# Set-up phase reordered: three-engine ring clear, split weight loads, earlier index load, and relocated set-up waits and operand splits

A Trainium2 kernel in raw Bass, reviewed for correctness before it was run.

## The reference

~~~python
import numpy as np
import jax
import jax.numpy as jnp
def _softmax(x, axis=-1):
    return jax.nn.softmax(x, axis=axis)
def _gelu(x):
    return jax.nn.gelu(x, approximate=True)
def _silu(x):
    return jax.nn.silu(x)
def _sigmoid(x):
    return jax.nn.sigmoid(x)
def _layernorm(x, axis=-1, eps=1e-05):
    m = jnp.mean(x, axis=axis, keepdims=True)
    v = jnp.var(x, axis=axis, keepdims=True)
    return (x - m) / jnp.sqrt(v + eps)
def _scatter_add(tgt, idx, src, axis=0):
    return tgt.at[idx].add(src)
def _segment_sum(src, seg, n):
    return jax.ops.segment_sum(src, seg, n)
kernel_name = 'mk_gnn_resnorm_d1_gnn_r8_1375a5'
def setup_inputs(seed: int=0):
    np.random.seed(seed)
    _w = jnp.asarray
    def _rec_inputs():
        import jax
        import jax.numpy as jnp
        _gk = jax.random.key(seed)
        x = -0.000202 + 1 * jax.random.normal(jax.random.fold_in(_gk, 1), (6250, 128), jnp.float32)
        _s = jax.random.randint(jax.random.fold_in(_gk, 2), (50000,), 0, 6250, jnp.int32)
        _d = jax.random.randint(jax.random.fold_in(_gk, 3), (50000,), 0, 6250, jnp.int32)
        _loop = jnp.arange(6250, dtype=jnp.int32)
        src = jnp.concatenate([_s, _d, _loop])
        dst = jnp.concatenate([_d, _s, _loop])
        _o = jnp.argsort(dst, stable=True)
        src = src[_o]
        dst = dst[_o]
        edge_type_40 = jax.random.randint(jax.random.fold_in(_gk, 13), (106250,), 0, 40, jnp.int32)
        return (x, src, dst, edge_type_40)
    x, src, dst, edge_type_40 = _rec_inputs()
    def _L0_gnn_setup():
        import jax, jax.numpy as jnp
        import numpy as np
        N, E, D, R = (6250, 200000, 128, 40)
        DIFFUSION_STEPS = 1
        key = jax.random.key(seed)
        ks = jax.random.split(key, 8)
        return {'h': jax.random.normal(ks[0], (N, D), dtype=jnp.float32), 'rFeatures': jax.random.normal(ks[1], (R, D), dtype=jnp.float32), 'relation_weights': jax.random.normal(ks[2], (R, D, D), dtype=jnp.float32) * (1.0 / np.sqrt(D)), 'loop_weight': jax.random.normal(ks[3], (D, D), dtype=jnp.float32) * (1.0 / np.sqrt(D)), 'norm': jax.random.uniform(ks[4], (N, 1), dtype=jnp.float32), 'edge_src': jax.random.randint(ks[5], (E,), 0, N, dtype=jnp.int32), 'edge_dst': jax.random.randint(ks[6], (E,), 0, N, dtype=jnp.int32), 'edge_type': jax.random.randint(ks[7], (E,), 0, R, dtype=jnp.int32)}
    _L0_gnn_all = _L0_gnn_setup()
    _L0_gnn_in = {k: v for k, v in _L0_gnn_all.items() if k in ('rFeatures', 'relation_weights', 'loop_weight')}
    del _L0_gnn_all
    return {'x': x, 'src': src, 'dst': dst, 'edge_type_40': edge_type_40, 'L0_gnn_rFeatures': _L0_gnn_in['rFeatures'], 'L0_gnn_relation_weights': _L0_gnn_in['relation_weights'], 'L0_gnn_loop_weight': _L0_gnn_in['loop_weight']}
def reference(x, src, dst, edge_type_40, L0_gnn_rFeatures, L0_gnn_relation_weights, L0_gnn_loop_weight):
    import jax
    import jax.numpy as jnp
    def _L0_gnn_ref(h, rFeatures, relation_weights, loop_weight, norm, edge_src, edge_dst, edge_type):
        import jax, jax.numpy as jnp
        import numpy as np
        N, E, D, R = (6250, 200000, 128, 40)
        DIFFUSION_STEPS = 1
        n, d = h.shape
        r = relation_weights.shape[0]
        seg = edge_dst.astype(jnp.int32) * r + edge_type.astype(jnp.int32)
        for _ in range(DIFFUSION_STEPS):
            S = jax.ops.segment_sum(h[edge_src], seg, num_segments=n * r).reshape(n, r, d)
            cnt = jax.ops.segment_sum(jnp.ones(edge_src.shape, h.dtype), seg, num_segments=n * r).reshape(n, r)
            agg = jnp.einsum('nrd,rdf->nf', S, relation_weights) + cnt @ rFeatures
            h = agg * norm
        h = jax.nn.relu(h + h @ loop_weight)
        return h
    deg = jnp.maximum(jax.ops.segment_sum(jnp.ones(dst.shape, jnp.float32), dst, num_segments=6250), 1.0)
    deg_isqrt = deg ** (-0.5)
    x = _layernorm(x + _L0_gnn_ref(x, L0_gnn_rFeatures, L0_gnn_relation_weights, L0_gnn_loop_weight, deg_isqrt[:, None], src, dst, edge_type_40), axis=-1)
    return x
_drawn_inputs = setup_inputs
def setup_inputs(seed=0):
    import zlib
    import numpy as np
    out = dict(_drawn_inputs(seed))
    spreads = {}
    factors = {}
    for name, (base, spread) in spreads.items():
        noise = np.random.default_rng([zlib.crc32(name.encode()), seed]).standard_normal(out[name].shape)
        drawn = base * np.exp(spread * noise) if base else spread * noise
        out[name] = jnp.asarray(drawn.astype(out[name].dtype))
    for name, factor in factors.items():
        out[name] = (out[name] * factor).astype(out[name].dtype)
    return out
~~~

## The kernel before

This version passed the check below.

~~~python
from contextlib import ExitStack
import concourse.bass as bass
from concourse import mybir
ALU = mybir.AluOpType
AX = mybir.AxisListType
F32 = mybir.dt.float32
BF16 = mybir.dt.bfloat16
FP16 = mybir.dt.float16
I32 = mybir.dt.int32
F32R = mybir.dt.float32r
P = 128
N, E, D, R = 6250, 106250, 128, 40
EPS = 1e-05
BANK = 512
BLOCK = P
BLOCKS = -(-N // BLOCK)
LAST_ROWS = N - (BLOCKS - 1) * BLOCK
TPB = 17
TILES = BLOCKS * TPB
FULL = E // P
REST = E - FULL * P
assert TILES * P >= E
WIN = 12
COLS = R + 1
SEGS = 5
SEG = BLOCK + WIN
AHEAD = 5
COLS_T = TILES + TPB
POS = 20
POS_LOAD = 4
ROUND_SHIFT = 10
ROUND_MULT = -(-(1 << ROUND_SHIFT) // SEGS)
assert all(b * ROUND_MULT >> ROUND_SHIFT == b // SEGS for b in range(BLOCKS + 1))
HOTS = 9
HALF = 8
HALVES = [range(0, HALF), range(HALF, TPB)]
BANKS = 6
REUSE = 5
assert AHEAD >= REUSE
PAIR = 2
assert HALF % PAIR == 0
SUMS_FROM = 4
SUMS_LATE = 4
LN_STEPS = 10
CHECKS = 6
ACT_CLEARS = 3
G_NODES = 448
G_CHUNKS = BLOCKS * BLOCK // G_NODES
G_RELS = 4
G_GROUPS = R // G_RELS
G_SETUP = 2
G_STEPS = 3 + R + 3 * G_CHUNKS
assert G_CHUNKS * G_NODES == BLOCKS * BLOCK and G_GROUPS * G_RELS == R
ROWS = 50
XP = N // ROWS
CHUNK = 10
CHUNKS = ROWS // CHUNK
PARTS = 2
def bank_of(k):
    return k % BANKS
assert all(bank_of(k) != bank_of(n % TPB) for k in range(TPB) for n in range(k + 1, k + REUSE))
def hot_of(k):
    return HOTS - 1 if k == TPB - 1 else k % (HOTS - 1)
def build(nc, x, src_main, src_rest, dst_main, dst_rest, type_main, type_rest, r_features, relation_w, loop_w, out):
    with ExitStack() as ctx:
        def sb(name, shape, dt):
            return ctx.enter_context(nc.sbuf_tensor(name, shape, dt))
        def psum(name, shape, dt=F32):
            return ctx.enter_context(nc.psum_tensor(name, shape, dt))
        def sem(name):
            return ctx.enter_context(nc.semaphore(name))
        x_parts = nc.dram_tensor("x_parts", [N, PARTS * D], F32, kind="Internal").ap()
        w = sb("w", [P, COLS, D], F32)
        loop = sb("loop", [P, D], F32)
        ident = sb("ident", [P, P], F32)
        ones = sb("ones", [P, P], F32)
        src = sb("src", [P, COLS_T], I32)
        dst_f = sb("dst_f", [P, COLS_T], F32)
        typ_f = sb("typ_f", [P, COLS_T], F32)
        rel_f = sb("rel_f", [P, COLS_T], F32)
        key_f = sb("key_f", [P, COLS_T], F32)
        pos = sb("pos", [1, BLOCKS * POS], I32)
        iota = sb("iota", [P, R * WIN], FP16)
        ring = sb("ring", [P, COLS, SEGS * SEG], F32)
        flat = ring[:].rearrange("p r n -> p (r n)")
        def pieces():
            at = 0
            while True:
                cols = yield (flat[:, at - cols:at] if at else None)
                at += cols
        def in_ring():
            made = pieces()
            next(made)
            return made.send
        piece = in_ring()
        x_all = piece(ROWS * D)[0:XP]
        parts_all = piece(ROWS * PARTS * D)[0:XP].bitcast(F32R).rearrange("p (n c d) -> p n c d", c=PARTS, d=D)
        dst, typ = (piece(COLS_T).bitcast(I32) for _ in range(2))
        seg_i, off_i = (piece(COLS_T)[0:1].bitcast(I32) for _ in range(2))
        after = piece(TILES)
        whole = piece(TPB * D).rearrange("p (k d) -> p k d", d=D)
        gap = piece(TILES)[0:1]
        blk_i = piece(TILES)[0:1].bitcast(I32)
        iota_i = piece(R * WIN).bitcast(I32)
        zeros = sb("zeros", [P, COLS, WIN], F32)
        worst = sb("worst", [P, CHECKS], F32)
        broken = sb("broken", [P, CHECKS], F32)
        broken_sum = sb("broken_sum", [1, 1], F32)
        general = sb("general", [1, 4], I32)
        piece = in_ring()
        g_agg, g_cnt = piece(BLOCKS * BLOCK), piece(BLOCKS * BLOCK)
        g_rows, g_rows_t, g_msg, g_type = (piece(P) for _ in range(4))
        g_hot, g_mask, g_from = piece(G_NODES), piece(R), piece(G_CHUNKS)
        idx = [sb(f"idx{h}", [P, len(HALVES[h])], I32) for h in range(2)]
        rows = sb("rows", [P, TPB, PARTS, D], F32R)
        hot = sb("hot", [P, HOTS, R * WIN], F32R)
        hot_node = sb("hot_node", [P, TPB, WIN], BF16)
        hot_type = sb("hot_type", [P, TPB, P], BF16)
        agg_sb = sb("agg_sb", [P, BLOCK], F32)
        cnt_sb = sb("cnt_sb", [P, BLOCK], F32)
        deg = sb("deg", [P, 1], F32)
        deg_root = sb("deg_root", [P, 1], F32)
        var_eps = sb("var_eps", [P, 1], F32)
        var_root = sb("var_root", [P, 1], F32)
        norm = sb("norm", [P, 1], F32)
        h_sb = sb("h_sb", [P, D], F32)
        x_blk = sb("x_blk", [P, D], F32)
        y_sb = sb("y_sb", [P, D], F32)
        y_sum = sb("y_sum", [P, 1], F32)
        mean = sb("mean", [P, 1], F32)
        y_mid = sb("y_mid", [P, D], F32)
        y_sq = sb("y_sq", [P, D], F32)
        rstd = sb("rstd", [P, 1], F32)
        out_sb = sb("out_sb", [P, D], F32)
        banks = [psum(f"win_ps{b}", [P, BANK]) for b in range(BANKS)]
        win_ps = [b[:, 0:COLS * WIN].rearrange("p (r n) -> p r n", n=WIN) for b in banks]
        agg_ps = psum("agg_ps", [P, BLOCK])
        fin_ps = psum("fin_ps", [P, D + 1])
        g_prod_ps = banks[5]
        g_turn_ps, g_agg_ps, g_cnt_ps = (
            banks[b][:, 0:n] for b, n in ((2, P), (3, G_NODES), (4, G_NODES)))
        broken_ps = fin_ps[0:1, 0:CHECKS]
        lo_ps = banks[0:2]
        x_loaded = [sem(f"x_loaded{c}") for c in range(CHUNKS)]
        edges_loaded = sem("edges_loaded")
        w_loaded = sem("w_loaded")
        loop_loaded = sem("loop_loaded")
        loop_done = sem("loop_done")
        padded = sem("padded")
        iota_done = sem("iota_done")
        const_done = sem("const_done")
        split_act = sem("split_act")
        split_dve = sem("split_dve")
        first_high = sem("first_high")
        first_split = sem("first_split")
        parts_stored = sem("parts_stored")
        meta = sem("meta")
        lo_spread = sem("lo_spread")
        pos_ready = sem("pos_ready")
        ring_zero = sem("ring_zero")
        broken_done = sem("broken_done")
        broken_summed = sem("broken_summed")
        path_known = sem("path_known")
        g_idx = sem("g_idx")
        g_gathered = sem("g_gathered")
        g_turned = sem("g_turned")
        g_copied = sem("g_copied")
        g_products = sem("g_products")
        g_step = sem("g_step")
        g_parts = sem("g_parts")
        idx_loaded = [sem(f"idx_loaded{h}") for h in range(2)]
        gathered = [sem(f"gathered{k}") for k in range(TPB)]
        types_ready = sem("types_ready")
        hot_ready = sem("hot_ready")
        tile_done = sem("tile_done")
        copied = sem("copied")
        added = sem("added")
        merged = sem("merged")
        cleared = sem("cleared")
        sums_done = sem("sums_done")
        agg_ready = sem("agg_ready")
        fin_done = sem("fin_done")
        ln = sem("ln")
        rooted = sem("rooted")
        x_blk_loaded = sem("x_blk_loaded")
        stored = sem("stored")
        def at_least(eng, s, v):
            if not isinstance(v, int) or v > 0:
                eng.wait_ge(s, v)
        def known(i, low):
            return not isinstance(i, int) or i >= low
        def seg_start(eng, block):
            if isinstance(block, int):
                return block % SEGS * SEG
            return eng.snap((block % SEGS) * SEG, min_val=0, max_val=(SEGS - 1) * SEG)
        def clear_ring(copy, segs):
            for s in segs:
                copy(ring[:, :, s * SEG:s * SEG + WIN], zeros[:])
                ins = copy(ring[:, :, s * SEG + BLOCK:(s + 1) * SEG], zeros[:])
            ins.then_inc(ring_zero, 1)
        def window(eng, regs, i, k):
            if k % POS_LOAD == 0:
                n = min(POS_LOAD, TPB - k)
                at = i * POS + k
                eng.load(regs[k:k + n], pos[0:1, at:at + n] if isinstance(i, int) else pos[0:1, bass.ds(at, n)])
            return eng.snap(regs[k], min_val=0, max_val=SEGS * SEG - WIN)
        def path(eng, in_order, in_general):
            eng.wait_ge(path_known, 1)
            which = eng.alloc_register(f"path_{eng.engine.name}")
            eng.load(which, general[0:1, 0:1])
            with eng.If_eq(which, 0):
                in_order()
            with eng.Else():
                in_general()
        def g_tiles(tile):
            def loop_on(eng):
                tile(0)
                with eng.Fori(1, TILES) as t:
                    tile(t)
            return loop_on
        def column(t):
            return slice(t, t + 1) if isinstance(t, int) else bass.ds(t, 1)
        def nodes(c):
            return slice(c * BLOCK, (c + 1) * BLOCK) if isinstance(c, int) else bass.ds(c * BLOCK, BLOCK)
        def g_finish(eng, step):
            step(3, False, False, False, True)
            with eng.Fori(4, BLOCKS + 1) as i:
                step(i, False, False, False, True)
            for i in range(BLOCKS + 1, BLOCKS + 3):
                step(i, False, False, False, True)
        block = ctx.enter_context(nc.Block())
        @block.sync
        def _(sp):
            for h, ks in enumerate(HALVES):
                sp.dma_start(idx[h][:], src_main[:, ks[0]:ks[-1] + 1]).then_inc(idx_loaded[h], 16)
            for t, main in ((dst, dst_main), (typ, type_main), (src, src_main)):
                sp.dma_start(t[:, 0:FULL], main).then_inc(edges_loaded, 16)
            sp.wait_ge(padded, 1)
            for t, rest in ((src, src_rest), (dst, dst_rest), (typ, type_rest)):
                sp.dma_start(t[0:REST, FULL:FULL + 1], rest).then_inc(edges_loaded, 16)
            x_v = x.rearrange("(p n) d -> p n d", n=ROWS)
            for c in range(CHUNKS):
                n = slice(c * CHUNK, (c + 1) * CHUNK)
                sp.dma_start(x_all.rearrange("p (n d) -> p n d", d=D)[:, n], x_v[:, n]).then_inc(x_loaded[c], 16)
            sp.dma_start(loop[:], loop_w).then_inc(loop_loaded, 16)
            parts_v = x_parts.rearrange("(p n) c -> p n c", n=ROWS)
            for c in range(CHUNKS):
                n = slice(c * CHUNK, (c + 1) * CHUNK)
                sp.wait_ge(split_dve, c + 1)
                sp.dma_start(parts_v[:, n], parts_all[:, n].rearrange("p n c d -> p n (c d)").bitcast(F32)).then_inc(
                    parts_stored, 16)
            sp.dma_start(w[:, 0:R, :], relation_w.rearrange("r d f -> d r f")).then_inc(w_loaded, 16)
            sp.wait_ge(const_done, 1)
            sp.dma_start(w[0:R, R, :], r_features).then_inc(w_loaded, 16)
            sp.dma_start(x_blk[:], x[0:P, :]).then_inc(x_blk_loaded, 16)
            sp.wait_ge(edges_loaded, 6 * 16)
            def load_indices(i):
                for h, ks in enumerate(HALVES):
                    for k in ks:
                        sp.wait_ge(gathered[k], i * 16)
                    t = i * TPB + ks[0]
                    sp.dma_start(idx[h][:], src[:, bass.ds(t, len(ks))]).then_inc(idx_loaded[h], 16)
            def in_order():
                with sp.Fori(1, BLOCKS) as i:
                    load_indices(i)
            def g_load(t):
                if isinstance(t, int):
                    for k in HALVES[0]:
                        sp.wait_ge(gathered[k], 16)
                else:
                    sp.wait_ge(g_step, t * G_STEPS + G_SETUP)
                sp.dma_start(idx[0][:, 0:1], src[:, column(t)]).then_inc(g_idx, 16)
            path(sp, in_order, lambda: g_tiles(g_load)(sp))
        @block.gpsimd
        def _(pool):
            nc.gpsimd.memset(src[:, FULL:], 0)
            nc.gpsimd.memset(typ[:, FULL:], 0)
            nc.gpsimd.memset(dst[:, FULL:], N).then_inc(padded, 1)
            nc.gpsimd.memset(w[:, R, :], 0.0)
            nc.gpsimd.memset(ones[:], 1.0)
            nc.gpsimd.memset(ident[:], 0.0).then_inc(const_done, 1)
            nc.gpsimd.iota(iota_i, pattern=[[1, R * WIN]], base=0, channel_multiplier=0)
            nc.gpsimd.iota(blk_i, pattern=[[1, BLOCKS], [0, TPB]], base=0, channel_multiplier=0).then_inc(iota_done, 1)
            pool.wait_ge(const_done, 1)
            nc.gpsimd.affine_select(out=ident[:], in_=ident[:], compare_op=ALU.not_equal, fill=1.0, base=0,
                                    pattern=[[-1, P]], channel_multiplier=1).then_inc(const_done, 1)
            for h, ks in enumerate(HALVES):
                pool.wait_ge(idx_loaded[h], 16)
                for k in ks:
                    pool.indirect_dma_start(
                        whole[:, k], None, x,
                        bass.IndirectOffsetOnAxis(ap=idx[h][:, k - ks[0]:k - ks[0] + 1], axis=0)).then_inc(gathered[k], 16)
            nc.gpsimd.memset(hot_type[:, :, R:], 0.0).then_inc(const_done, 1)
            pool.wait_ge(const_done, 2)
            pool.wait_ge(loop_loaded, 16)
            nc.gpsimd.tensor_tensor(loop[:], loop[:], ident[:], ALU.add).then_inc(loop_done, 1)
            free = [pool.alloc_register(f"free{h}") for h in range(2)]
            def gathers(i):
                for h, ks in enumerate(HALVES):
                    pool.wait_ge(idx_loaded[h], (i + 1) * 16)
                    pool.wait_ge(tile_done, free[h])
                    pool.reg_add(free[1 - h], free[h], len(HALVES[1 - h]))
                    for k in ks:
                        pool.indirect_dma_start(
                            rows[:, k].rearrange("p c d -> p (c d)").bitcast(F32), None, x_parts,
                            bass.IndirectOffsetOnAxis(ap=idx[h][:, k - ks[0]:k - ks[0] + 1], axis=0),
                        ).then_inc(gathered[k], 16)
            def in_order():
                pool.wait_ge(parts_stored, CHUNKS * 16)
                pool.reg_mov(free[0], HALF)
                with pool.Fori(1, BLOCKS) as i:
                    gathers(i)
            def g_gather():
                pool.indirect_dma_start(g_rows, None, x, bass.IndirectOffsetOnAxis(ap=idx[0][:, 0:1], axis=0)).then_inc(
                    g_gathered, 16)
            def in_general():
                pool.wait_ge(g_step, G_SETUP)
                pool.wait_ge(g_idx, 16)
                g_gather()
                want, then = (pool.alloc_register(f"g_want{n}") for n in range(2))
                pool.reg_mov(then, 2 * 16)
                with pool.Fori(1, TILES):
                    pool.reg_mov(want, then)
                    pool.wait_ge(g_idx, want)
                    pool.reg_add(then, want, 16)
                    g_gather()
            path(pool, in_order, in_general)
        @block.scalar
        def _(act):
            for c in range(CHUNKS):
                n = slice(c * CHUNK, (c + 1) * CHUNK)
                m = slice(c * CHUNK * D, (c + 1) * CHUNK * D)
                act.wait_ge(x_loaded[c], 16)
                nc.scalar.copy(parts_all[:, n, 0, :], x_all[:, m].rearrange("p (n d) -> p n d", d=D)).then_inc(
                    split_act, 1)
            for ks in HALVES:
                for k in ks:
                    act.wait_ge(gathered[k], 16)
                at = slice(ks[0], ks[-1] + 1)
                nc.scalar.copy(rows[:, at, 0], whole[:, at]).then_inc(first_high, 1)
            regs = [act.alloc_register(f"act_pos{k}") for k in range(TPB)]
            def step(i, tiles, sums, late, fin):
                if tiles and isinstance(i, int):
                    act.wait_ge(pos_ready, 1)
                for k in range(TPB):
                    if tiles:
                        t = i * TPB + k
                        if k == 0:
                            if isinstance(i, int) and i == 0:
                                act.wait_ge(ring_zero, 2)
                            if known(i, 4):
                                act.wait_ge(cleared, i - 3)
                        start = window(act, regs, i, k)
                        act.wait_ge(tile_done, t + 1)
                        at_least(act, copied, t)
                        nc.scalar.copy(ring[:, :, bass.ds(start + 1, WIN - 1)],
                                       win_ps[bank_of(k)][:, :, 1:WIN]).then_inc(copied, 1)
                    if sums and k == 8:
                        c = i - 2
                        if known(i, 3):
                            act.wait_ge(merged, i - 2)
                        at_least(act, fin_done, c)
                        if not tiles or not known(i, 3):
                            act.wait_ge(copied, min(i, BLOCKS) * TPB)
                            act.wait_ge(added, min(i, BLOCKS) * TPB)
                        s = seg_start(act, c)
                        nc.scalar.copy(cnt_sb[:], ring[:, R, bass.ds(s, BLOCK)] if not isinstance(s, int) else
                                       ring[:, R, s:s + BLOCK]).then_inc(agg_ready, 1)
                    if late and k == SUMS_LATE - 1:
                        act.wait_ge(sums_done, i - 2)
                        nc.scalar.copy(agg_sb[:], agg_ps[:]).then_inc(agg_ready, 1)
                    if fin:
                        c = i - 3
                        if k == 7:
                            act.wait_ge(ln, c * LN_STEPS + 1)
                            nc.scalar.sqrt(deg_root[:], deg[:]).then_inc(rooted, 1)
                        if k == 12 and known_less(i, BLOCKS + 2):
                            act.wait_ge(ln, c * LN_STEPS + 4)
                            nxt = x[(c + 1) * P:min((c + 2) * P, N), :] if isinstance(c, int) else x[
                                bass.ds((c + 1) * P, P), :]
                            act.dma_start(x_blk[0:nxt.shape[0], :], nxt).then_inc(x_blk_loaded, 16)
                        if k == 14:
                            act.wait_ge(ln, c * LN_STEPS + 8)
                            nc.scalar.sqrt(var_root[:], var_eps[:]).then_inc(rooted, 1)
                        if k == 16:
                            act.wait_ge(ln, (c + 1) * LN_STEPS)
                            to = out[c * P:min((c + 1) * P, N), :] if isinstance(c, int) else out[bass.ds(c * P, P), :]
                            act.dma_start(to, out_sb[0:to.shape[0], :]).then_inc(stored, 16)
            def known_less(i, high):
                return not isinstance(i, int) or i < high
            def g_turn(t):
                act.wait_ge(g_turned, t + 1)
                nc.scalar.copy(g_rows_t, g_turn_ps).then_inc(g_copied, 1)
            def g_finish_step(i, tiles, sums, late, fin):
                c = i - 3
                act.wait_ge(g_step, G_SETUP + TILES * G_STEPS)
                at_least(act, fin_done, c)
                nc.scalar.copy(cnt_sb[:], g_cnt[:, nodes(c)]).then_inc(agg_ready, 1)
                act.wait_ge(sums_done, c + 1)
                nc.scalar.copy(agg_sb[:], agg_ps[:]).then_inc(agg_ready, 1)
                step(i, tiles, sums, late, fin)
            def in_general():
                g_tiles(g_turn)(act)
                g_finish(act, g_finish_step)
            def in_order():
                act.wait_ge(parts_stored, CHUNKS * 16)
                act.wait_ge(pos_ready, 1)
                clear_ring(nc.scalar.copy, range(0, ACT_CLEARS))
                run(act, step)
            path(act, in_order, in_general)
            act.wait_ge(stored, BLOCKS * 16)
        @block.vector
        def _(dve):
            done = [0]
            def chain(ins):
                done[0] += 1
                ins.then_inc(meta, 1)
                dve.wait_ge(meta, done[0])
            nc.vector.memset(zeros[:], 0.0)
            dve.wait_ge(iota_done, 1)
            nc.vector.tensor_copy(iota[:], iota_i)
            dve.wait_ge(edges_loaded, 6 * 16)
            nc.vector.tensor_copy(typ_f[:], typ)
            chain(nc.vector.tensor_copy(dst_f[:], dst))
            dve.wait_ge(lo_spread, 1)
            half = COLS_T // 2
            for b in range(2):
                c = slice(b * half, (b + 1) * half)
                ins = nc.vector.tensor_tensor(rel_f[:, c], dst_f[:, c], lo_ps[b][:, 0:half], ALU.subtract)
            chain(ins)
            chain(nc.vector.scalar_tensor_tensor(out=key_f[:], in0=typ_f[:], scalar=float(WIN), in1=rel_f[:],
                                                 op0=ALU.mult, op1=ALU.add))
            for c in range(CHUNKS):
                n = slice(c * CHUNK, (c + 1) * CHUNK)
                dve.wait_ge(split_act, c + 1)
                nc.vector.tensor_tensor(
                    parts_all[:, n, 1, :], x_all[:, c * CHUNK * D:(c + 1) * CHUNK * D].rearrange("p (n d) -> p n d", d=D),
                    parts_all[:, n, 0, :].bitcast(F32), ALU.subtract).then_inc(split_dve, 1)
            def split_first(h):
                at = slice(HALVES[h][0], HALVES[h][-1] + 1)
                dve.wait_ge(first_high, h + 1)
                nc.vector.tensor_tensor(rows[:, at, 1], whole[:, at], rows[:, at, 0].bitcast(F32), ALU.subtract).then_inc(
                    first_split, 1)
            split_first(0)
            first = half - 1
            nc.vector.tensor_tensor(after[:, 0:first], dst_f[:, 0:first], lo_ps[0][:, 1:half], ALU.subtract)
            chain(nc.vector.tensor_tensor(after[:, first:TILES], dst_f[:, first:TILES],
                                          lo_ps[1][:, 0:TILES - first], ALU.subtract))
            chain(nc.vector.memset(worst[:], 0.0))
            nc.vector.tensor_reduce(worst[:, 0:1], rel_f[:, 0:TILES], AX.X, ALU.min)
            nc.vector.tensor_reduce(worst[:, 1:2], after, AX.X, ALU.max)
            chain(nc.vector.tensor_tensor(gap, dst_f[0:1, 1:TILES + 1], dst_f[0:1, 0:TILES], ALU.subtract))
            nc.vector.tensor_reduce(worst[0:1, 2:3], gap, AX.X, ALU.max)
            nc.vector.tensor_copy(worst[0:1, 3:4], dst_f[0:1, 0:1])
            chain(nc.vector.tensor_scalar(seg_i[:], dst[0:1, :], 7, None, ALU.arith_shift_right))
            chain(nc.vector.tensor_tensor(gap, seg_i[:, 0:TILES], blk_i, ALU.subtract))
            nc.vector.tensor_reduce(worst[0:1, 4:5], gap, AX.X, ALU.max)
            chain(nc.vector.tensor_reduce(worst[0:1, 5:6], gap, AX.X, ALU.min))
            for n, (op, limit) in enumerate(((ALU.is_lt, 0), (ALU.is_gt, 0), (ALU.is_gt, WIN - 1), (ALU.is_gt, WIN - 1),
                                             (ALU.is_gt, 1), (ALU.is_lt, -1))):
                ins = nc.vector.tensor_scalar(broken[:, n:n + 1], worst[:, n:n + 1], float(limit), None, op)
            ins.then_inc(broken_done, 1)
            split_first(1)
            dve.wait_ge(broken_summed, 1)
            chain(nc.vector.reduce_sum(broken_sum[:], broken_ps, AX.X))
            nc.vector.tensor_copy(general[0:1, 0:1], broken_sum[:]).then_inc(path_known, 1)
            rounds = seg_i[:, 0:TILES]
            chain(nc.vector.tensor_scalar(off_i, dst[0:1, :], BLOCK - 1, None, ALU.bitwise_and))
            chain(nc.vector.scalar_tensor_tensor(out=blk_i, in0=seg_i[:, 0:TILES], scalar=float(SEG),
                                                 in1=off_i[:, 0:TILES], op0=ALU.mult, op1=ALU.add))
            chain(nc.vector.tensor_scalar(rounds, rounds, float(ROUND_MULT), None, ALU.mult))
            chain(nc.vector.tensor_scalar(rounds, rounds, ROUND_SHIFT, None, ALU.arith_shift_right))
            nc.vector.scalar_tensor_tensor(
                out=pos[:].rearrange("p (b k) -> p b k", k=POS)[:, :, 0:TPB], in0=rounds.rearrange("p (b k) -> p b k", k=TPB), scalar=-float(SEGS * SEG),
                in1=blk_i.rearrange("p (b k) -> p b k", k=TPB), op0=ALU.mult, op1=ALU.add,
            ).then_inc(pos_ready, 1)
            regs = [dve.alloc_register(f"dve_pos{k}") for k in range(TPB)]
            def one_hot(t, buffer):
                nc.vector.tensor_scalar(hot[:, buffer], iota[:], key_f[:, column(t)], None, ALU.is_equal).then_inc(
                    hot_ready, 1)
            def one_hot_types(i, h):
                ks, t = HALVES[h], i * TPB + HALVES[h][0]
                n = len(ks)
                ts = slice(t, t + n) if isinstance(t, int) else bass.ds(t, n)
                at = slice(ks[0], ks[0] + n)
                nc.vector.tensor_tensor(
                    hot_node[:, at], iota[:, 0:WIN].unsqueeze(1).to_broadcast([P, n, WIN]),
                    rel_f[:, ts].unsqueeze(2).to_broadcast([P, n, WIN]), ALU.is_equal)
                nc.vector.tensor_tensor(
                    hot_type[:, at, 0:R], iota[:, 0:R].unsqueeze(1).to_broadcast([P, n, R]),
                    typ_f[:, ts].unsqueeze(2).to_broadcast([P, n, R]), ALU.is_equal).then_inc(types_ready, 1)
            def finish(c, k):
                if k == 6:
                    dve.wait_ge(fin_done, c + 1)
                    nc.vector.tensor_scalar(deg[:], fin_ps[:, D:D + 1], 1.0, None, ALU.max).then_inc(ln, 1)
                if k == 8:
                    dve.wait_ge(rooted, 2 * c + 1)
                    nc.vector.reciprocal(norm[:], deg_root[:]).then_inc(ln, 1)
                if k == 9:
                    dve.wait_ge(ln, c * LN_STEPS + 2)
                    nc.vector.tensor_scalar(h_sb[:], fin_ps[:, 0:D], norm[:], 0.0, ALU.mult, ALU.max).then_inc(ln, 1)
                if k == 10:
                    dve.wait_ge(ln, c * LN_STEPS + 3)
                    dve.wait_ge(x_blk_loaded, (c + 1) * 16)
                    nc.vector.tensor_tensor(y_sb[:], h_sb[:], x_blk[:], ALU.add).then_inc(ln, 1)
                if k == 11:
                    dve.wait_ge(ln, c * LN_STEPS + 4)
                    nc.vector.reduce_sum(y_sum[:], y_sb[:], AX.X).then_inc(ln, 1)
                    dve.wait_ge(ln, c * LN_STEPS + 5)
                    nc.vector.tensor_scalar(mean[:], y_sum[:], 1.0 / D, None, ALU.mult).then_inc(ln, 1)
                if k == 12:
                    dve.wait_ge(ln, c * LN_STEPS + 6)
                    nc.vector.tensor_scalar(y_mid[:], y_sb[:], mean[:], None, ALU.subtract).then_inc(ln, 1)
                if k == 13:
                    dve.wait_ge(ln, c * LN_STEPS + 7)
                    nc.vector.tensor_tensor_reduce(out=y_sq[:], in0=y_mid[:], in1=y_mid[:], scale=1.0 / D, scalar=EPS,
                                                   op0=ALU.mult, op1=ALU.add, accum_out=var_eps[:]).then_inc(ln, 1)
                if k == 15:
                    dve.wait_ge(rooted, 2 * c + 2)
                    nc.vector.reciprocal(rstd[:], var_root[:]).then_inc(ln, 1)
                if k == 15:
                    dve.wait_ge(ln, c * LN_STEPS + 9)
                    at_least(dve, stored, c * 16)
                    nc.vector.tensor_scalar(out_sb[:], y_mid[:], rstd[:], None, ALU.mult).then_inc(ln, 1)
            def merge(i, tiles):
                dve.wait_ge(added, i * TPB if tiles else BLOCKS * TPB)
                if not tiles:
                    dve.wait_ge(copied, BLOCKS * TPB)
                head, tail = seg_start(dve, i - 2), seg_start(dve, i - 3)
                nc.vector.tensor_tensor(
                    ring[:, :, bass.ds(head, WIN)], ring[:, :, bass.ds(head, WIN)],
                    ring[:, :, bass.ds(tail + BLOCK, WIN)], ALU.add).then_inc(merged, 1)
            def clear(i):
                dve.wait_ge(merged, i - 2)
                dve.wait_ge(sums_done, i - 2)
                dve.wait_ge(agg_ready, 2 * (i - 2))
                old = seg_start(dve, i - 3)
                nc.vector.tensor_copy(ring[:, :, bass.ds(old, WIN)], zeros[:])
                nc.vector.tensor_copy(ring[:, :, bass.ds(old + BLOCK, WIN)], zeros[:]).then_inc(cleared, 1)
            def step(i, tiles, sums, late, fin):
                c = i - 3
                for k in range(TPB):
                    if sums and known(i, 3) and k == 1:
                        merge(i, tiles)
                    if tiles:
                        t = i * TPB + k
                        if k == 4:
                            one_hot_types(i, 1)
                        if k == 8 and known(i, 3):
                            clear(i)
                        if k == 13:
                            one_hot_types(i + 1, 0)
                        one_hot(t + AHEAD, hot_of((k + AHEAD) % TPB))
                        start = window(dve, regs, i, k)
                        dve.wait_ge(copied, t + 1)
                        at_least(dve, added, t)
                        if k == 0 and known(i, 4):
                            dve.wait_ge(cleared, i - 3)
                        a = ring[:, :, bass.ds(start, 1)]
                        nc.vector.tensor_tensor(a, a, win_ps[bank_of(k)][:, :, 0:1], ALU.add).then_inc(added, 1)
                    if fin:
                        finish(c, k)
            def in_order():
                one_hot_types(0, 0)
                for t in range(AHEAD):
                    one_hot(t, hot_of(t))
                dve.wait_ge(parts_stored, CHUNKS * 16)
                dve.wait_ge(pos_ready, 1)
                clear_ring(nc.vector.tensor_copy, range(ACT_CLEARS, SEGS))
                dve.wait_ge(ring_zero, 2)
                run(dve, step)
            def g_tile(t):
                n = [t * G_STEPS + G_SETUP]
                def then(ins):
                    n[0] = n[0] + 1
                    ins.then_inc(g_step, 1)
                    dve.wait_ge(g_step, n[0])
                then(nc.vector.tensor_scalar(g_mask, iota[:, 0:R], typ_f[:, column(t)], None, ALU.is_equal))
                then(nc.vector.tensor_scalar(g_type, iota[:, 0:P], typ_f[:, column(t)], None, ALU.is_equal))
                then(nc.vector.tensor_scalar(g_from, iota[:, 0:G_CHUNKS], -float(G_NODES), dst_f[:, column(t)], ALU.mult,
                                             ALU.add))
                for r in range(R):
                    if r % G_RELS == 0:
                        dve.wait_ge(g_products, t * G_GROUPS + r // G_RELS + 1)
                    product = g_prod_ps[:, r % G_RELS * D:(r % G_RELS + 1) * D]
                    if r == 0:
                        then(nc.vector.tensor_scalar(g_msg, product, g_mask[:, 0:1], None, ALU.mult))
                    else:
                        then(nc.vector.scalar_tensor_tensor(out=g_msg, in0=product, scalar=g_mask[:, r:r + 1], in1=g_msg,
                                                            op0=ALU.mult, op1=ALU.add))
                for q in range(G_CHUNKS):
                    then(nc.vector.tensor_scalar(g_hot, iota[:, 0:G_NODES], g_from[:, q:q + 1], None, ALU.is_equal))
                    dve.wait_ge(g_parts, t * G_CHUNKS + q + 1)
                    at = slice(q * G_NODES, (q + 1) * G_NODES)
                    then(nc.vector.tensor_tensor(g_agg[:, at], g_agg[:, at], g_agg_ps, ALU.add))
                    then(nc.vector.tensor_tensor(g_cnt[:, at], g_cnt[:, at], g_cnt_ps, ALU.add))
            def in_general():
                dve.wait_ge(parts_stored, CHUNKS * 16)
                dve.wait_ge(pos_ready, 1)
                nc.vector.memset(g_agg, 0.0).then_inc(g_step, 1)
                nc.vector.memset(g_cnt, 0.0).then_inc(g_step, 1)
                dve.wait_ge(g_step, G_SETUP)
                g_tiles(g_tile)(dve)
                g_finish(dve, step)
            path(dve, in_order, in_general)
        @block.tensor
        def _(pe):
            pe.wait_ge(meta, 1)
            pe.wait_ge(const_done, 2)
            half = COLS_T // 2
            for b in range(2):
                ins = nc.tensor.matmul(lo_ps[b][:, 0:half], ones[0:1, :], dst_f[0:1, b * half:(b + 1) * half],
                                       start=True, stop=True)
            ins.then_inc(lo_spread, 1)
            pe.wait_ge(broken_done, 1)
            nc.tensor.matmul(broken_ps, ones[:, 0:1], broken[:], start=True, stop=True).then_inc(broken_summed, 1)
            pe.wait_ge(w_loaded, 2 * 16)
            pe.wait_ge(loop_done, 1)
            pe.wait_ge(const_done, 3)
            def tile(i, k):
                t = i * TPB + k
                if k % PAIR == 0:
                    if k in (0, HALF):
                        pe.wait_ge(types_ready, 2 * i + 1 + k // HALF)
                    pair = range(k, min(k + PAIR, TPB))
                    last = i * TPB + pair[-1]
                    if known(last, REUSE):
                        pe.wait_ge(added, last - REUSE + 1)
                    else:
                        pe.wait_ge(hot_ready, last + 1)
                    for n in pair:
                        nc.tensor.matmul(banks[bank_of(n)][:, R * WIN:COLS * WIN], hot_type[:, n], hot_node[:, n],
                                         start=True, stop=True)
                if known(i, 1):
                    pe.wait_ge(gathered[k], (i + 1) * 16)
                else:
                    pe.wait_ge(first_split, 1 if k < HALF else 2)
                for part in range(PARTS):
                    ins = nc.tensor.matmul(banks[bank_of(k)][:, 0:R * WIN], rows[:, k, part, :], hot[:, hot_of(k)],
                                           start=False, stop=(part == PARTS - 1), skip_group_check=True)
                ins.then_inc(tile_done, 1)
            def relations(slot, seg):
                rs = range(COLS * slot // slots, COLS * (slot + 1) // slots)
                for r in rs:
                    ins = nc.tensor.matmul(agg_ps[:], w[:, r, :], ring[:, r, bass.ds(seg, BLOCK)], start=(r == 0),
                                           stop=(r == COLS - 1))
                if COLS - 1 in rs:
                    ins.then_inc(sums_done, 1)
            slots = TPB - SUMS_FROM + SUMS_LATE
            def step(i, tiles, sums, late, fin):
                if late:
                    last_seg = seg_start(pe, i - 3)
                if sums:
                    seg = seg_start(pe, i - 2)
                for k in range(TPB):
                    if tiles:
                        tile(i, k)
                    if fin and k == 5:
                        c = i - 3
                        pe.wait_ge(agg_ready, 2 * (c + 1))
                        at_least(pe, ln, (c - 1) * LN_STEPS + 3)
                        nc.tensor.matmul(fin_ps[:, D:D + 1], cnt_sb[:], ones[:, 0:1], start=True, stop=True)
                        nc.tensor.matmul(fin_ps[:, 0:D], agg_sb[:], loop[:], start=True, stop=True).then_inc(fin_done, 1)
                    if late and k < SUMS_LATE:
                        relations(TPB - SUMS_FROM + k, last_seg)
                    if sums and k >= SUMS_FROM:
                        if k == SUMS_FROM:
                            if known(i, 3):
                                pe.wait_ge(merged, i - 2)
                            else:
                                pe.wait_ge(added, i * TPB)
                            at_least(pe, agg_ready, 2 * (i - 2))
                        relations(k - SUMS_FROM, seg)
            def g_tile(t):
                pe.wait_ge(g_gathered, (t + 1) * 16)
                nc.tensor.transpose(g_turn_ps, g_rows, ident[:]).then_inc(g_turned, 1)
                pe.wait_ge(g_copied, t + 1)
                for j in range(G_GROUPS):
                    at_least(pe, g_step, t * G_STEPS + G_SETUP + 3 + j * G_RELS)
                    nc.tensor.matmul(g_prod_ps[:], g_rows_t,
                                     w[:, j * G_RELS:(j + 1) * G_RELS, :].rearrange("p r f -> p (r f)"),
                                     start=True, stop=True).then_inc(g_products, 1)
                for q in range(G_CHUNKS):
                    pe.wait_ge(g_step, t * G_STEPS + G_SETUP + 3 + R + 3 * q + 1)
                    nc.tensor.matmul(g_agg_ps, g_msg, g_hot, start=True, stop=True)
                    nc.tensor.matmul(g_cnt_ps, g_type, g_hot, start=True, stop=True).then_inc(g_parts, 1)
            def g_finish_step(i, tiles, sums, late, fin):
                c = i - 3
                pe.wait_ge(g_step, G_SETUP + TILES * G_STEPS)
                at_least(pe, agg_ready, 2 * c)
                nc.tensor.matmul(agg_ps[:], w[:, R, :], g_cnt[:, nodes(c)], start=True, stop=False)
                nc.tensor.matmul(agg_ps[:], ident[:], g_agg[:, nodes(c)], start=False, stop=True).then_inc(sums_done, 1)
                step(i, tiles, sums, late, fin)
            def in_general():
                g_tiles(g_tile)(pe)
                g_finish(pe, g_finish_step)
            path(pe, lambda: run(pe, step), in_general)
def run(eng, step):
    for i in range(4):
        step(i, True, i >= 2, i >= 3, i >= 3)
    with eng.Fori(4, BLOCKS) as i:
        step(i, True, True, True, True)
    for i in range(BLOCKS, BLOCKS + 3):
        step(i, False, i < BLOCKS + 2, True, True)
_OUT = (N, D)
def kernel(x, src, dst, edge_type_40, L0_gnn_rFeatures, L0_gnn_relation_weights, L0_gnn_loop_weight):
    import numpy as np
    import concourse.bacc as bacc
    from concourse.bass_utils import run_bass_kernel_spmd
    nc = bacc.Bacc("TRN2", target_bir_lowering=False, num_devices=1)
    arrays = {"x": np.ascontiguousarray(x)}
    for name, a in (("src", src), ("dst", dst), ("type", edge_type_40)):
        a = np.asarray(a)
        arrays[f"{name}_main"] = np.ascontiguousarray(a[:FULL * P].reshape(FULL, P).T)
        arrays[f"{name}_rest"] = np.ascontiguousarray(a[FULL * P:].reshape(REST, 1))
    arrays["r_features"] = np.ascontiguousarray(L0_gnn_rFeatures)
    arrays["relation_w"] = np.ascontiguousarray(L0_gnn_relation_weights)
    arrays["loop_w"] = np.ascontiguousarray(L0_gnn_loop_weight)
    args = [nc.dram_tensor(k, a.shape, mybir.dt.from_np(a.dtype), kind="ExternalInput").ap() for k, a in arrays.items()]
    out = nc.dram_tensor("out", _OUT, F32, kind="ExternalOutput").ap()
    build(nc, *args, out)
    r = run_bass_kernel_spmd(nc, [arrays], core_ids=[0])
    return r.results[0]["out"]
~~~

## The change

The change shortens the set-up before the first block. Zeroing the ring is shared by Vector, Scalar and GpSimd, the relation weights arrive in eight smaller loads, and the indices of block 1 are fetched before the path is chosen. TensorE waits for the weights and the loop matrix only where they are first used. Vector splits two chunks of `x` earlier and publishes the path flag and window positions before splitting the second half of block 0's gathered rows.

~~~diff
--- before.py
+++ after.py
@@ -41,10 +41,13 @@
 assert HALF % PAIR == 0
 SUMS_FROM = 4
 SUMS_LATE = 4
 LN_STEPS = 10
+W_LOAD = 5
+W_LOADS = R // W_LOAD + 1
+EARLY = 2
 CHECKS = 6
-ACT_CLEARS = 3
+CLEARS = range(0, 1), range(1, 3), range(3, SEGS)
 G_NODES = 448
 G_CHUNKS = BLOCKS * BLOCK // G_NODES
 G_RELS = 4
 G_GROUPS = R // G_RELS
@@ -248,26 +251,29 @@
                 n = slice(c * CHUNK, (c + 1) * CHUNK)
                 sp.wait_ge(split_dve, c + 1)
                 sp.dma_start(parts_v[:, n], parts_all[:, n].rearrange("p n c d -> p n (c d)").bitcast(F32)).then_inc(
                     parts_stored, 16)
-            sp.dma_start(w[:, 0:R, :], relation_w.rearrange("r d f -> d r f")).then_inc(w_loaded, 16)
-            sp.wait_ge(const_done, 1)
-            sp.dma_start(w[0:R, R, :], r_features).then_inc(w_loaded, 16)
-            sp.dma_start(x_blk[:], x[0:P, :]).then_inc(x_blk_loaded, 16)
             sp.wait_ge(edges_loaded, 6 * 16)
             def load_indices(i):
                 for h, ks in enumerate(HALVES):
                     for k in ks:
                         sp.wait_ge(gathered[k], i * 16)
                     t = i * TPB + ks[0]
-                    sp.dma_start(idx[h][:], src[:, bass.ds(t, len(ks))]).then_inc(idx_loaded[h], 16)
+                    sp.dma_start(idx[h][:], src[:, t:t + len(ks)] if isinstance(i, int) else src[
+                        :, bass.ds(t, len(ks))]).then_inc(idx_loaded[h], 16)
+            load_indices(1)
+            w_v = relation_w.rearrange("r d f -> d r f")
+            for r in range(0, R, W_LOAD):
+                sp.dma_start(w[:, r:r + W_LOAD, :], w_v[:, r:r + W_LOAD]).then_inc(w_loaded, 16)
+            sp.wait_ge(const_done, 1)
+            sp.dma_start(w[0:R, R, :], r_features).then_inc(w_loaded, 16)
+            sp.dma_start(x_blk[:], x[0:P, :]).then_inc(x_blk_loaded, 16)
             def in_order():
-                with sp.Fori(1, BLOCKS) as i:
+                with sp.Fori(2, BLOCKS) as i:
                     load_indices(i)
             def g_load(t):
                 if isinstance(t, int):
-                    for k in HALVES[0]:
-                        sp.wait_ge(gathered[k], 16)
+                    sp.wait_ge(idx_loaded[0], 2 * 16)
                 else:
                     sp.wait_ge(g_step, t * G_STEPS + G_SETUP)
                 sp.dma_start(idx[0][:, 0:1], src[:, column(t)]).then_inc(g_idx, 16)
             path(sp, in_order, lambda: g_tiles(g_load)(sp))
@@ -306,8 +312,10 @@
                             bass.IndirectOffsetOnAxis(ap=idx[h][:, k - ks[0]:k - ks[0] + 1], axis=0),
                         ).then_inc(gathered[k], 16)
             def in_order():
                 pool.wait_ge(parts_stored, CHUNKS * 16)
+                pool.wait_ge(pos_ready, 1)
+                clear_ring(nc.gpsimd.tensor_copy, CLEARS[2])
                 pool.reg_mov(free[0], HALF)
                 with pool.Fori(1, BLOCKS) as i:
                     gathers(i)
             def g_gather():
@@ -346,9 +354,9 @@
                     if tiles:
                         t = i * TPB + k
                         if k == 0:
                             if isinstance(i, int) and i == 0:
-                                act.wait_ge(ring_zero, 2)
+                                act.wait_ge(ring_zero, len(CLEARS))
                             if known(i, 4):
                                 act.wait_ge(cleared, i - 3)
                         start = window(act, regs, i, k)
                         act.wait_ge(tile_done, t + 1)
@@ -404,9 +412,9 @@
                 g_finish(act, g_finish_step)
             def in_order():
                 act.wait_ge(parts_stored, CHUNKS * 16)
                 act.wait_ge(pos_ready, 1)
-                clear_ring(nc.scalar.copy, range(0, ACT_CLEARS))
+                clear_ring(nc.scalar.copy, CLEARS[1])
                 run(act, step)
             path(act, in_order, in_general)
             act.wait_ge(stored, BLOCKS * 16)
         @block.vector
@@ -421,22 +429,25 @@
             nc.vector.tensor_copy(iota[:], iota_i)
             dve.wait_ge(edges_loaded, 6 * 16)
             nc.vector.tensor_copy(typ_f[:], typ)
             chain(nc.vector.tensor_copy(dst_f[:], dst))
+            def split_x(chunks):
+                for c in chunks:
+                    n = slice(c * CHUNK, (c + 1) * CHUNK)
+                    dve.wait_ge(split_act, c + 1)
+                    nc.vector.tensor_tensor(
+                        parts_all[:, n, 1, :], x_all[:, c * CHUNK * D:(c + 1) * CHUNK * D].rearrange("p (n d) -> p n d", d=D),
+                        parts_all[:, n, 0, :].bitcast(F32), ALU.subtract).then_inc(split_dve, 1)
+            split_x(range(EARLY))
             dve.wait_ge(lo_spread, 1)
             half = COLS_T // 2
             for b in range(2):
                 c = slice(b * half, (b + 1) * half)
                 ins = nc.vector.tensor_tensor(rel_f[:, c], dst_f[:, c], lo_ps[b][:, 0:half], ALU.subtract)
             chain(ins)
             chain(nc.vector.scalar_tensor_tensor(out=key_f[:], in0=typ_f[:], scalar=float(WIN), in1=rel_f[:],
                                                  op0=ALU.mult, op1=ALU.add))
-            for c in range(CHUNKS):
-                n = slice(c * CHUNK, (c + 1) * CHUNK)
-                dve.wait_ge(split_act, c + 1)
-                nc.vector.tensor_tensor(
-                    parts_all[:, n, 1, :], x_all[:, c * CHUNK * D:(c + 1) * CHUNK * D].rearrange("p (n d) -> p n d", d=D),
-                    parts_all[:, n, 0, :].bitcast(F32), ALU.subtract).then_inc(split_dve, 1)
+            split_x(range(EARLY, CHUNKS))
             def split_first(h):
                 at = slice(HALVES[h][0], HALVES[h][-1] + 1)
                 dve.wait_ge(first_high, h + 1)
                 nc.vector.tensor_tensor(rows[:, at, 1], whole[:, at], rows[:, at, 0].bitcast(F32), ALU.subtract).then_inc(
@@ -459,9 +470,8 @@
             for n, (op, limit) in enumerate(((ALU.is_lt, 0), (ALU.is_gt, 0), (ALU.is_gt, WIN - 1), (ALU.is_gt, WIN - 1),
                                              (ALU.is_gt, 1), (ALU.is_lt, -1))):
                 ins = nc.vector.tensor_scalar(broken[:, n:n + 1], worst[:, n:n + 1], float(limit), None, op)
             ins.then_inc(broken_done, 1)
-            split_first(1)
             dve.wait_ge(broken_summed, 1)
             chain(nc.vector.reduce_sum(broken_sum[:], broken_ps, AX.X))
             nc.vector.tensor_copy(general[0:1, 0:1], broken_sum[:]).then_inc(path_known, 1)
             rounds = seg_i[:, 0:TILES]
@@ -473,8 +483,9 @@
             nc.vector.scalar_tensor_tensor(
                 out=pos[:].rearrange("p (b k) -> p b k", k=POS)[:, :, 0:TPB], in0=rounds.rearrange("p (b k) -> p b k", k=TPB), scalar=-float(SEGS * SEG),
                 in1=blk_i.rearrange("p (b k) -> p b k", k=TPB), op0=ALU.mult, op1=ALU.add,
             ).then_inc(pos_ready, 1)
+            split_first(1)
             regs = [dve.alloc_register(f"dve_pos{k}") for k in range(TPB)]
             def one_hot(t, buffer):
                 nc.vector.tensor_scalar(hot[:, buffer], iota[:], key_f[:, column(t)], None, ALU.is_equal).then_inc(
                     hot_ready, 1)
@@ -565,10 +576,10 @@
                 for t in range(AHEAD):
                     one_hot(t, hot_of(t))
                 dve.wait_ge(parts_stored, CHUNKS * 16)
                 dve.wait_ge(pos_ready, 1)
-                clear_ring(nc.vector.tensor_copy, range(ACT_CLEARS, SEGS))
-                dve.wait_ge(ring_zero, 2)
+                clear_ring(nc.vector.tensor_copy, CLEARS[0])
+                dve.wait_ge(ring_zero, len(CLEARS))
                 run(dve, step)
             def g_tile(t):
                 n = [t * G_STEPS + G_SETUP]
                 def then(ins):
@@ -613,10 +624,8 @@
                                        start=True, stop=True)
             ins.then_inc(lo_spread, 1)
             pe.wait_ge(broken_done, 1)
             nc.tensor.matmul(broken_ps, ones[:, 0:1], broken[:], start=True, stop=True).then_inc(broken_summed, 1)
-            pe.wait_ge(w_loaded, 2 * 16)
-            pe.wait_ge(loop_done, 1)
             pe.wait_ge(const_done, 3)
             def tile(i, k):
                 t = i * TPB + k
                 if k % PAIR == 0:
@@ -658,8 +667,10 @@
                     if fin and k == 5:
                         c = i - 3
                         pe.wait_ge(agg_ready, 2 * (c + 1))
                         at_least(pe, ln, (c - 1) * LN_STEPS + 3)
+                        if isinstance(c, int) and c == 0:
+                            pe.wait_ge(loop_done, 1)
                         nc.tensor.matmul(fin_ps[:, D:D + 1], cnt_sb[:], ones[:, 0:1], start=True, stop=True)
                         nc.tensor.matmul(fin_ps[:, 0:D], agg_sb[:], loop[:], start=True, stop=True).then_inc(fin_done, 1)
                     if late and k < SUMS_LATE:
                         relations(TPB - SUMS_FROM + k, last_seg)
@@ -669,8 +680,10 @@
                                 pe.wait_ge(merged, i - 2)
                             else:
                                 pe.wait_ge(added, i * TPB)
                             at_least(pe, agg_ready, 2 * (i - 2))
+                            if not known(i, 3):
+                                pe.wait_ge(w_loaded, W_LOADS * 16)
                         relations(k - SUMS_FROM, seg)
             def g_tile(t):
                 pe.wait_ge(g_gathered, (t + 1) * 16)
                 nc.tensor.transpose(g_turn_ps, g_rows, ident[:]).then_inc(g_turned, 1)
@@ -691,8 +704,9 @@
                 nc.tensor.matmul(agg_ps[:], w[:, R, :], g_cnt[:, nodes(c)], start=True, stop=False)
                 nc.tensor.matmul(agg_ps[:], ident[:], g_agg[:, nodes(c)], start=False, stop=True).then_inc(sums_done, 1)
                 step(i, tiles, sums, late, fin)
             def in_general():
+                pe.wait_ge(w_loaded, W_LOADS * 16)
                 g_tiles(g_tile)(pe)
                 g_finish(pe, g_finish_step)
             path(pe, lambda: run(pe, step), in_general)
 def run(eng, step):
~~~

## The check

The check is the build for the chip, then a run in the instruction-level simulator with its race detector on. The run must end, and the outputs must be finite and agree with the reference within bounds. The ways it can end:

A. it passes
B. a data race: two accesses to the same memory (SBUF, PSUM or DRAM) that nothing orders, a PSUM bank conflict among them
C. a semaphore race: a wait that different increments can meet, or an increment or clear that is not ordered with a wait and can change what the wait sees
D. deadlock or hang: instructions wait on each other for ever, whether the build finds the cycle, the simulator stops, or the run times out
E. NaN or inf turns up in an output or on the way
F. wrong values: finite, but they differ from the reference by more than the check allows
G. a read of memory that was never written or still holds another tile's data, or an access out of bounds
H. the build refuses the kernel: no space, an operand or instruction that the hardware rules do not allow, or a check of the builder such as low-precision accumulation
I. the chip stops the program with an error

## The review, before the run

**Ring and the set-up buffers inside it (highest risk).** The set-up tensors are pieces of `flat`, which is `ring`. In floats per partition:
- `x_all` is 0..6400 and `parts_all` runs to 19200.
- `dst`, `typ`, `seg_i` and `off_i` run to 22600, and `after` to 23433.
- `whole` is 23433..25609.
- `gap`, `blk_i` and `iota_i` run to 27755.

`clear_ring` writes columns `s*140..+12` and `s*140+128..+140` of all 41 rows of 700, so it cuts through every piece. All set-up reads must therefore finish before any clear.

The clears on Scalar and GpSimd are guarded by `path_known`, `parts_stored` at 160 and `pos_ready` at 1. Previously `split_first(1)` stood before the instruction that raises `pos_ready`, so `pos_ready` covered it. Now it follows that `.then_inc(pos_ready, 1)`.

`split_first(1)` reads `whole[:, 8:17]`, which is floats 24457..25609. Row 35 of the ring begins at 24500:
- Scalar's segment 1 clear writes 24640..24652.
- GpSimd's segment 3 clear writes 24920..24932.

Both lie inside that read. The Trainium skill's "Trainium Architecture — The Big Picture" says engines run in parallel and synchronize only through semaphores, so another semaphore would have to close this:
- `parts_stored` follows from `split_dve` 10, which precedes `split_first(0)`.
- `path_known` and `broken_summed` come earlier still.
- `first_split` is waited on by TensorE alone.
- `ring_zero` is waited on after the clears.

Nothing orders Vector's read against either clear. A clear that landed first would put zeros into the low half of `rows`.

GpSimd has a second gap. Its wait on `first_high` 2 used to reach it through Vector and `pos_ready`. `pos_ready` now implies only `first_high` 1. Its clear is therefore also unordered against Scalar's copy from `whole[:, 8:17]` and against the landing of gathers 8..16. The long `parts_stored` wait probably hides this in time, but it creates no ordering.

Vector's own clear of segment 0 comes after `split_first(1)` on the same queue.

**Ring clear counts.** `CLEARS` covers segments 0, 1–2 and 3–4 once each. Three increments meet waits of `len(CLEARS)` = 3 on Scalar and Vector. `zeros` is written on Vector long before `pos_ready`.

**Indices.** `load_indices(1)` waits for all gathers of block 0, so it does not overwrite `idx` in flight. It raises `idx_loaded` to 32, which `gathers(1)` expects. The loop starts at 2, so the remaining counts are unchanged. In the general path `g_load(0)` waits for `idx_loaded[0]` at 32 before it rewrites `idx[0]`.

**Weights.** Eight loads of five relations plus `r_features` give 9*16 = 144, equal to `W_LOADS * 16`. TensorE waits at `i == 2`, `k == SUMS_FROM`, before the first `relations`; the late relations come at `i == 3`. The general path waits on entry. The memset of `w[:, R, :]` precedes `const_done` 1, for which SP waits.

**Loop matrix.** `loop_done` is awaited at `c == 0`, which is an unrolled step on both paths, so every use is covered.

**Early splits.** `split_x(range(EARLY))` needs only `split_act` 1 and 2, fed by `x` loads already queued. `split_dve` still counts to 10 in chunk order. TensorE's `lo_ps` matmuls need `meta` 1, already raised. No wait cycle was found.

**Rows and PSUM.** TensorE still waits `first_split` 1 or 2 before reading block 0, and gathers into `rows` wait on `tile_done`. The PSUM banks and their guards are unchanged.

**Numerics and operand rules.** The arithmetic is unchanged. GpSimd's new copies are fp32 within SBUF, and the slices stay in bounds.

**Least trusted place:** `split_first(1)` after `pos_ready`, against `clear_ring` on Scalar and GpSimd.

Chances: A 8%, B 86%, C 1%, D 1%, E 0.5%, F 2%, G 0.5%, H 0.8%, I 0.2%.

Forecast: B.

## The result

The version failed with a data race.

~~~text
RaceCondition: Single-core race (core 0)
WRITE(ring) without proper synchronization with prior op READ(ring) which is DVE instruction #39, but this WRITE is only synchronized with DVE instructions through #38.
Prior Instruction I-1695 : DVE TensorTensor wait:S[first_high]>=2 out=[dt.float32r@rows_set+2176:[[4352, 128], [256, 9], [1, 128]]] in=[dt.float32@ring_set+24457:[[28700, 128], [1, 1152]], dt.float32@rows_set+2048:[[4352, 128], [256, 9], [1, 128]]] op=AluOpType.subtract  update:S[first_split]++1
Current Instruction I-381 : ACT TensorCopy wait:S[pos_ready]>=1 out=[dt.float32@ring_set+140:[[28700, 128], [700, 41], [1, 12]]] in=[dt.float32@zeros_set:[[492, 128], [1, 492]]] 
~~~

## The repair

A later version passed the same check. Against the failing version:

~~~diff
--- before.py
+++ after.py
@@ -314,6 +314,7 @@
             def in_order():
                 pool.wait_ge(parts_stored, CHUNKS * 16)
                 pool.wait_ge(pos_ready, 1)
+                pool.wait_ge(first_split, len(HALVES))
                 clear_ring(nc.gpsimd.tensor_copy, CLEARS[2])
                 pool.reg_mov(free[0], HALF)
                 with pool.Fori(1, BLOCKS) as i:
@@ -413,6 +414,7 @@
             def in_order():
                 act.wait_ge(parts_stored, CHUNKS * 16)
                 act.wait_ge(pos_ready, 1)
+                act.wait_ge(first_split, len(HALVES))
                 clear_ring(nc.scalar.copy, CLEARS[1])
                 run(act, step)
             path(act, in_order, in_general)
@@ -577,6 +579,7 @@
                     one_hot(t, hot_of(t))
                 dve.wait_ge(parts_stored, CHUNKS * 16)
                 dve.wait_ge(pos_ready, 1)
+                dve.wait_ge(first_split, len(HALVES))
                 clear_ring(nc.vector.tensor_copy, CLEARS[0])
                 dve.wait_ge(ring_zero, len(CLEARS))
                 run(dve, step)
@@ -608,6 +611,7 @@
             def in_general():
                 dve.wait_ge(parts_stored, CHUNKS * 16)
                 dve.wait_ge(pos_ready, 1)
+                dve.wait_ge(first_split, len(HALVES))
                 nc.vector.memset(g_agg, 0.0).then_inc(g_step, 1)
                 nc.vector.memset(g_cnt, 0.0).then_inc(g_step, 1)
                 dve.wait_ge(g_step, G_SETUP)
~~~

## Which parts matter

Each of these was run through the same check:

- the repair without its part at lines 611 to 611 (from `nc.vector.memset(g_agg, 0.0).then_inc(g_step, 1)`) of the failing version: passed the check
- only the part of the repair at lines 317 to 317 (from `clear_ring(nc.gpsimd.tensor_copy, CLEARS[2])`) of the failing version: failed with a data race, as before
- only the part of the repair at lines 416 to 416 (from `clear_ring(nc.scalar.copy, CLEARS[1])`) of the failing version: failed with a data race, as before
- only the part of the repair at lines 580 to 580 (from `clear_ring(nc.vector.tensor_copy, CLEARS[0])`) of the failing version: failed with a data race, as before
- only the part of the repair at lines 611 to 611 (from `nc.vector.memset(g_agg, 0.0).then_inc(g_step, 1)`) of the failing version: failed with a data race, as before
- the repair without its part at lines 317 to 317 (from `clear_ring(nc.gpsimd.tensor_copy, CLEARS[2])`) of the failing version: failed with a data race, as before

## Why

**The overlap.** `whole` is not a tensor of its own. It is a piece of `flat`, which is the memory of `ring`. It starts at float 23433 of each partition, so `whole[:, 8:17]` covers 1152 floats from 23433 + 8*128 = 24457. The message's `ring_set+24457` with `[1, 1152]` is that read, made by `split_first(1)`.

`clear_ring(nc.scalar.copy, CLEARS[1])` begins with segment 1, at offset 140, with 12 floats in each of 41 rows spaced 700 apart. The message's write `ring_set+140:[[28700, 128], [700, 41], [1, 12]]` is this copy. In row 35 it covers 24640..24652, inside the read.

**The lost order.** In the passing version `split_first(1)` stood before `dve.wait_ge(broken_summed, 1)`, and so before the instructions that raise `path_known` and `pos_ready`. A wait on either therefore covered the read.

The change moved the call to just after `).then_inc(pos_ready, 1)`. Between its copy out of `whole[:, 8:17]` and its clear, Scalar still waits only on `path_known`, `parts_stored` at 80 (`CHUNKS` is 5) and `pos_ready` at 1. All three can be met before the read finishes. `parts_stored` depends on the fifth and last `split_dve`, which precedes even `split_first(0)`. Hence the message: the write is synchronized with DVE through #38, while the read is #39. The new GpSimd clear, `clear_ring(nc.gpsimd.tensor_copy, CLEARS[2])`, has the same guards and the same gap; in row 35 its segment 3 starts at 24920.

**The repair.** `wait_ge(first_split, len(HALVES))` waits for 2. Only `split_first(0)` and `split_first(1)` raise `first_split`, once each, so 2 means that both reads are complete. `split_first(1)` itself waits for `first_high` at 2, so the wait also covers Scalar's copy out of `whole[:, 8:17]` and the gathers that filled it. This is a cure: it restores the order that moving the call took away.

- **Line 317 (GpSimd):** needed. The repair without it fails with a data race. That run's message is not printed, so which accesses it named is not shown.
- **Line 416 (Scalar):** by the code, needed. It guards the very write in the message, and nothing orders the waits added on GpSimd and Vector before Scalar's clear. The repair without it was not run. Line 416 alone is not enough, which agrees with the GpSimd gap.
- **Line 580 (Vector's own clear):** not settled. Segment 0 also cuts the read, at 24500..24512 for instance, but reader and writer are both Vector instructions in program order. Line 580 alone fails. The repair without it was not run, nor was the pair of lines 317 and 416 without the others.
- **Line 611 (general path):** no part in this fault. The repair passes without it. The general path's pieces end at float 13558, below the start of `whole` at 23433, so the two `memset` calls cannot touch that read.

The run of line 317 alone shows that at least one of lines 416, 580 and 611 must accompany it, and line 611 can be left out. The code argues for lines 317 and 416 at least (not run as a pair).

The index loads, weight counts and `loop_done` wait appear in no printed message. The repair leaves them alone and passes.

## On a chip

The missing order is real on a chip too: "Trainium Architecture — The Big Picture" says that engines run in parallel and synchronize only through semaphores. By the code, if a clear landed after Scalar's copy and before Vector's read, the low part would become 0 minus the high part, so the two parts of those features would cancel in block 0, with no error raised. Whether the long `parts_stored` wait hides this in practice is not shown.

## The review in hindsight

The forecast was right, and so was the place. The deciding step was the remark that `pos_ready` covered the split before, and that now "it follows that `.then_inc(pos_ready, 1)`". The offsets 24457 and 24640 then showed that the bytes really overlap, and the message confirms both. That GpSimd's clear needs a guard of its own is borne out by the run without line 317; which of its two gaps that run met is not shown.

Several statements were wrong, though none changes the verdict. `CHUNKS` is `ROWS // CHUNK`, which is 5, so the full count of `parts_stored` is 80 and `split_dve` ends at 5, not 160 and 10. `path_known` and `broken_summed` are raised after `split_first(0)`, not "earlier still", though before `split_first(1)`. In the passing version GpSimd did not wait on `pos_ready`; the order after `first_high` 2 reached it through `path_known`.

The review also says a clear that landed first "would put zeros into the low half of `rows`". The instruction subtracts the high part, `rows[:, at, 0]`, from `whole`. With Scalar's copy already made, the low half would hold the negative of the high half, and the two would cancel.

One point stays open. The review says of Vector's own clear only that it comes after `split_first(1)` "on the same queue". The repair adds a wait there as well, and no run leaves out only that wait, so no run shows whether it is needed.

## What to carry to other kernels

When an instruction moves past the one that raises a semaphore, list every waiter on that semaphore and ask which earlier reads and writes it was also covering. Here `pos_ready` protected a read of `whole` that had nothing to do with window positions. Where set-up buffers are pieces of a larger tensor, compute their offsets and lay later writes over them. When a clear is shared among engines, check for each engine what orders its clear after every earlier read and write of those bytes: a wait on Scalar alone did not pass the check.
